# A change to a kernel

A Trainium2 kernel in raw Bass. Each change is traced through the code before it is run; then its result is given, and at the end why.

## The inputs

From the reference program:

~~~python
kernel_name = 'mk_gps_d4_gnn_r32_3acf6d'
~~~

The reference program's inputs, by name, type and shape:

~~~text
x: float32 [3125, 256]
src: int32 [50000]
dst: int32 [50000]
edge_weight: float32 [50000]
node_vec: float32 [3125]
L0_gnn_weight: float32 [256, 256]
L0_gnn_bias: float32 [256]
L0_mix_Wq: float32 [256, 256]
L0_mix_bq: float32 [256]
L0_mix_Wk: float32 [256, 256]
L0_mix_bk: float32 [256]
L0_mix_Wv: float32 [256, 256]
L0_mix_bv: float32 [256]
L0_mix_Wo: float32 [256, 256]
L0_mix_bo: float32 [256]
L0_mix_W1: float32 [256, 1024]
L0_mix_b1: float32 [1024]
L0_mix_W2: float32 [1024, 256]
L0_mix_b2: float32 [256]
L0_mix_ln1_g: float32 [256]
L0_mix_ln1_b: float32 [256]
L0_mix_ln2_g: float32 [256]
L0_mix_ln2_b: float32 [256]
L0_ffn_Wr: float32 [256, 8]
L0_ffn_br: float32 [8]
L0_ffn_W1: float32 [8, 256, 256]
L0_ffn_b1: float32 [8, 256]
L0_ffn_g1: float32 [8, 256]
L0_ffn_be1: float32 [8, 256]
L0_ffn_m1: float32 [8, 256]
L0_ffn_v1: float32 [8, 256]
L0_ffn_W2: float32 [8, 256, 256]
L0_ffn_b2: float32 [8, 256]
L0_ffn_g2: float32 [8, 256]
L0_ffn_be2: float32 [8, 256]
L0_ffn_m2: float32 [8, 256]
L0_ffn_v2: float32 [8, 256]
L0_ffn_Wo: float32 [8, 256, 256]
L0_ffn_bo: float32 [8, 256]
L1_gnn_W1: float32 [512, 256]
L1_gnn_a_src1: float32 [1, 4, 128]
L1_gnn_a_dst1: float32 [1, 4, 128]
L1_gnn_b1: float32 [512]
L1_gnn_W2: float32 [256, 512]
L1_gnn_a_src2: float32 [1, 1, 256]
L1_gnn_a_dst2: float32 [1, 1, 256]
L1_gnn_b2: float32 [256]
L1_mix_kln_weight: float32 [8, 1, 32]
L1_mix_kln_bias: float32 [8, 1, 32]
L1_mix_vln_weight: float32 [8, 1, 32]
L1_mix_vln_bias: float32 [8, 1, 32]
L1_ffn_Wr: float32 [256, 8]
L1_ffn_W1s: float32 [256, 1024]
L1_ffn_b1s: float32 [1024]
L1_ffn_W2s: float32 [1024, 256]
L1_ffn_b2s: float32 [256]
L1_ffn_W1p: float32 [8, 256, 1024]
L1_ffn_b1p: float32 [8, 1024]
L1_ffn_W2p: float32 [8, 1024, 256]
L1_ffn_b2p: float32 [8, 256]
L2_gnn_W1: float32 [256, 256]
L2_gnn_a_src1: float32 [4, 64]
L2_gnn_a_dst1: float32 [4, 64]
L2_gnn_b1: float32 [256]
L2_gnn_W2: float32 [256, 256]
L2_gnn_a_src2: float32 [1, 256]
L2_gnn_a_dst2: float32 [1, 256]
L2_gnn_b2: float32 [256]
L2_mix_t: float32 [4]
L2_mix_w_qkv: float32 [256, 384]
L2_mix_mem_kv: float32 [2, 4, 32, 4]
L2_mix_w_out: float32 [128, 256]
L2_mix_b_out: float32 [256]
L2_mix_g_out: float32 [256]
L2_mix_g_pre: float32 [256]
L2_ffn_attention_mask: float32 [8, 1, 1, 128]
L2_ffn_wr: float32 [256, 1]
L2_ffn_br: float32 [1]
L2_ffn_w1: float32 [256, 1024]
L2_ffn_b1: float32 [1024]
L2_ffn_w2: float32 [1024, 256]
L2_ffn_b2: float32 [256]
L3_gnn_gat_w: float32 [256, 256]
L3_gnn_gat_a_src: float32 [4, 64]
L3_gnn_gat_a_tgt: float32 [4, 64]
L3_gnn_gat_b: float32 [256]
L3_gnn_ln_local_g: float32 [256]
L3_gnn_ln_local_b: float32 [256]
L3_gnn_ln_global_g: float32 [256]
L3_gnn_ln_global_b: float32 [256]
L3_gnn_ln2_g: float32 [256]
L3_gnn_ln2_b: float32 [256]
L3_gnn_in_proj_w: float32 [512, 256]
L3_gnn_conv_w: float32 [256, 4]
L3_gnn_conv_b: float32 [256]
L3_gnn_x_proj_w: float32 [48, 256]
L3_gnn_dt_proj_w: float32 [256, 16]
L3_gnn_dt_proj_b: float32 [256]
L3_gnn_A_log: float32 [256, 16]
L3_gnn_D_param: float32 [256]
L3_gnn_out_proj_w: float32 [256, 256]
L3_gnn_wl: float32 [256, 256]
L3_gnn_wg: float32 [256, 256]
L3_gnn_ff1_w: float32 [512, 256]
L3_gnn_ff1_b: float32 [512]
L3_gnn_ff2_w: float32 [256, 512]
L3_gnn_ff2_b: float32 [256]
L3_mix_Wq: float32 [256, 256]
L3_mix_Wk: float32 [256, 256]
L3_mix_Wv: float32 [256, 256]
L3_mix_Wm: float32 [256, 256]
L3_mix_W1: float32 [512, 512]
L3_mix_W2: float32 [512, 256]
L3_mix_g1: float32 [256]
L3_mix_b1: float32 [256]
L3_mix_g2: float32 [256]
L3_mix_b2: float32 [256]
L3_ffn_gate_w: float32 [256, 8]
L3_ffn_gate_b: float32 [8]
L3_ffn_w1: float32 [8, 256, 1024]
L3_ffn_b1: float32 [8, 1024]
L3_ffn_w2: float32 [8, 1024, 256]
L3_ffn_b2: float32 [8, 256]
~~~

## The kernel

This version passes the check below. Parts that the changes do not touch are left out, as marked.

~~~python
from contextlib import ExitStack
import concourse.bass as bass
from concourse import mybir
from concourse.alu_op_type import AluOpType as ALU
F32 = mybir.dt.float32
BF16 = mybir.dt.bfloat16
I32 = mybir.dt.int32
ACT = mybir.ActivationFunctionType
AX = mybir.AxisListType
ts = bass.ts
N = 3125
E = 50000
# ... lines 13 to 20 left out
FE = -(-E // 128)
F = -(-FE // 4) * 4
# ... lines 23 to 26 left out
ET = NG * EB
# ... lines 28 to 49 left out
    def sem(self, name):
        s = self.nc.alloc_semaphore(f"{name}_{self.n}")
        self.sems.append(s)
        return s
# ... lines 54 to 61 left out
    def __init__(self, eng, sem, base=0):
        self.eng, self.sem, self.base, self.n = eng, sem, base, 0
# ... lines 64 to 300 left out
def rows_to_cols(nc, G, rows, M, dst, add=False):
    mo = M // 128
    with Stage(nc) as s:
        turned, out_done = [s.sem(x) for x in ("turned", "out")]
        with nc.Block() as block:
            @block.tensor
            def _(pe):
                pe.sem_inc(turned, U)
                for i in range(T // U):
                    for u in range(U):
                        pe.wait_ge(out_done, i * U + u + 1)
                        for m in range(mo):
                            mm = pe.transpose(G.PS[:, u, m * P:(m + 1) * P], rows[:, i * U + u, ts(m, 128)], G.ident[0:P, 0:P])
# ... lines 314 to 329 left out
def elu_to_cols(nc, G, rows, M, dst):
    mo = M // 128
    with Stage(nc) as s:
# ... lines 333 to 335 left out
        with nc.Block() as block:
            @block.tensor
            def _(pe):
                for t in range(T):
# ... lines 340 to 342 left out
                    for m in range(mo):
                        mm = pe.transpose(PS[:, t % 6, m * P:(m + 1) * P], rows[:, t, ts(m, 128)], G.ident[0:P, 0:P])
# ... lines 345 to 530 left out
def finish(nc, G, src, out):
    with Stage(nc) as s:
        rows = s.sb("rows", [P, T, D])
        by_row = src[:, :, 0:N].rearrange("p m (q t) -> p m q t", t=T)
        stored, turned, out_done = [s.sem(x) for x in ("stored", "turned", "out")]
        def store(eng, j):
            for i in range(j, T // U, 2):
                eng.wait_ge(out_done, (i + 1) * U)
                eng.dma_start(out.rearrange("(p t) d -> p t d", t=T)[:, i * U:(i + 1) * U, :],
                              rows[:, i * U:(i + 1) * U, :]).then_inc(stored, 16)
        with nc.Block() as block:
# ... lines 542 to 558 left out
            def _(v):
                for t in range(T):
                    v.wait_ge(turned, t + 1)
                    v.tensor_copy(rows[:, t, :], G.PS[0:P, t % 6, 0:D]).then_inc(out_done, 1)
def cols_to_rows(nc, G, src, rows, kb=KD):
    with Stage(nc) as s:
        turned, out_done = [s.sem(x) for x in ("turned", "out")]
        with nc.Block() as block:
# ... lines 567 to 576 left out
            def _(v):
                v.sem_inc(out_done, U)
                for i in range(T // U):
                    for u in range(U):
                        t = i * U + u
                        v.wait_ge(turned, U + t + 1)
                        v.tensor_copy(rows[:, ts(t, 1), :].rearrange("p a m -> p (a m)"),
# ... lines 584 to 692 left out
class Spread(Idle):
    def __init__(self, G, s, put, top, far):
        self.G, self.put, self.top, self.far = G, put, top, far
        self.rows = s.sb("token_rows", [P, T, D])
# ... lines 697 to 705 left out
    def vector_first(self, v):
        for t in range(T):
            v.wait_ge(self.turned, t + 1)
            v.tensor_copy(self.rows[:, t, :], self.G.PS[0:P, 6 + t % 2, 0:D]).then_inc(self.copied, 1)
    def gpsimd(self, pool):
        for t in range(T):
            pool.wait_ge(self.copied, t + 1)
            for a in range(self.top):
                pool.indirect_dma_start(self.far[:, :], bass.IndirectOffsetOnAxis(ap=self.put[:, t, a:a + 1], axis=0),
                                        self.rows[:, t, :], None).then_inc(self.moved, 16)
# ... lines 716 to 752 left out
def experts_ffn(nc, G, w1, b1, w2, b2, F, func, n, S, NT, tile_expert):
    MH, RB = F // 128, S // 128
    with Stage(nc) as s:
# ... lines 756 to 764 left out
        rows = lambda of, t: of[ts(t, S), :].rearrange("(a p) d -> p a d", p=128)
        expert = lambda eng, t: t if tile_expert is None else eng.value_load(tile_expert[0:1, ts(t, 1)], min_val=0, max_val=n - 1)
        with nc.Block() as block:
            @block.sync
            def _(sp):
                sp.sem_inc(freed, 2)
                for i in range(NT // 2):
                    for j in range(2):
# ... lines 773 to 775 left out
                        sp.dma_start(X[j][:, :, :], rows(G.slots, t)).then_inc(loaded[j], 16)
# ... lines 777 to 846 left out
            def _(pool):
                for i in range(NT // 2):
                    for j in range(2):
                        t = i * 2 + j
                        pool.wait_ge(y_done, 2 + (t + 1) * RB)
                        pool.dma_start(rows(G.results, t), Y[j][:, :, :]).then_inc(stored[j], 16)
# ... lines 853 to 867 left out
def routed_ffn(nc, G, I, wr, br, experts, n, top, func, S, shared=None):
# ... lines 869 to 893 left out
def bn_ffn(nc, G, I, out, n_exp=8):
# ... lines 895 to 981 left out
                    c(v.tensor_tensor(SH[:, l, :], SH[:, l, :], a("be"), ALU.add))
# ... lines 983 to 1120 left out
def outer_sums(nc, G, Kr, Vr, dst, ksum=None, kb=KD, extra=None, scale=1.0):
    with Stage(nc) as s:
        Z = s.sb("Z", [P, 128])
        S = s.sb("S", [128, kb])
# ... lines 1125 to 1209 left out
def key_value_sums(nc, G, wk, wv, bk, bv, kv, ksum):
    V0, RS = D, 4
    with Stage(nc) as s:
# ... lines 1213 to 1216 left out
        S = s.sb("S", [128, KD])
# ... lines 1218 to 1410 left out
                    pe.matmul(G.PS[:, 1, 0:HID], G.ones[:, :], tr[:, :], start=True, stop=True).then_inc(turned, 1)
                @block.scalar
                def _(act):
                    act.wait_ge(ready, 3)
                    act.activation(R[:, :, 0:HID], R[:, :, 0:HID], ACT.Exp).then_inc(exp_done, 1)
                    act.activation(K, K, ACT.Exp).then_inc(exp_done, 1)
                    act.activation(mem[:, 0, :], mem[:, 0, :], ACT.Exp).then_inc(exp_done, 1)
            outer_sums(nc, G, R[:, :, HID:2 * HID], R[:, :, 2 * HID:3 * HID], ctxm, sums, kb=1,
                       extra=(mem[:, 0, :], mem[:, 1, :]))
            def divide(c, v):
                c(v.tensor_reduce(part[:, :], sums[:, 0, :], AX.X, ALU.max))
                c(v.reciprocal(part[:, :], part[:, :]))
                c(v.tensor_scalar(ctxm[:, 0, :], ctxm[:, 0, :], part[:, 0:1], None, ALU.mult))
                c(v.memset(q[:, :, N:NC], 0.0))
            vec_steps(nc, divide)
            rows_to_cols(nc, G, R[:, :, 0:HID], HID, q)
        attend_cols(nc, G, q, ctxm, None, q, kb=1)
        y = xr
        dense_cols(nc, G, q, 1, p("w_out"), KD, y, bias=G.vec("L2_mix_b_out"))
        rms_cols(nc, G, y, G.xT, G.vec("L2_mix_g_out"), add=G.xT)
        add_cols(nc, flat3(G.xT), flat3(G.xn))
def mix3(nc, G, I):
    p = lambda n: I["L3_mix_" + n]
    with Stage(nc) as s:
        q = s.sb("q", [128, KD, NC])
        linear_attention(nc, G, p("Wq"), p("Wk"), p("Wv"), None, None, None, q)
        cat = s.sb("cat", [128, 4, NC])
        msg = cat[:, 2:4, :]
        dense_cols(nc, G, q, KD, p("Wm"), KD, msg)
        norm_cols(nc, G, msg, msg, gain=G.vec("L3_mix_g1"), shift=G.vec("L3_mix_b1"))
        copy_cols(nc, cat[:, 0:2, :], G.xn[:, :, :])
        ffn(nc, G, cat, 4, p("W1"), G.zero, p("W2"), G.zero, 512, ACT.Relu, q, base=False)
        norm_cols(nc, G, q, G.xT, gain=G.vec("L3_mix_g2"), shift=G.vec("L3_mix_b2"), add=G.xT)
        add_cols(nc, flat3(G.xT), flat3(G.xn))
class ScoreWeights:
    def __init__(self, G, I, s):
        p = lambda n: I[n]
        flat3a, flat2a = lambda n: p(n).rearrange("a h c -> (a h c)"), lambda n: p(n).rearrange("h c -> (h c)")
        self.G = G
        self.layers = [(p("L1_gnn_W1"), 2, 512, 4, flat3a("L1_gnn_a_src1"), flat3a("L1_gnn_a_dst1")),
                       (p("L1_gnn_W2"), 4, D, 1, flat3a("L1_gnn_a_src2"), flat3a("L1_gnn_a_dst2")),
                       (p("L2_gnn_W1_T"), 2, D, 4, flat2a("L2_gnn_a_src1"), flat2a("L2_gnn_a_dst1")),
                       (p("L2_gnn_W2_T"), 2, D, 1, flat2a("L2_gnn_a_src2"), flat2a("L2_gnn_a_dst2")),
                       (p("L3_gnn_gat_w"), 2, D, 4, flat2a("L3_gnn_gat_a_src"), flat2a("L3_gnn_gat_a_tgt"))]
        self.A = [s.sb(f"A{i}", [128, W // 128, 2 * H]) for i, (_, _, W, H, _, _) in enumerate(self.layers)]
        self.Wt = [s.sb(f"Wt{i}", [128, W // 128, kc * 128]) for i, (_, kc, W, _, _, _) in enumerate(self.layers)]
        self.O = [s.sb(f"O{i}", [128, kc, 2 * H]) for i, (_, kc, _, H, _, _) in enumerate(self.layers)]
        self.zeroed, self.mm_done, self.copied, self.stored = [s.sem("score_" + x) for x in ("zeroed", "mm", "copied", "stored")]
        self.loaded = [s.sem(f"score_loaded{i}") for i in range(len(self.layers))]
    def gpsimd(self, pool):
        for a in self.A:
            pool.memset(a[:, :, :], 0.0).then_inc(self.zeroed, 1)
    def load(self, act):
        for i, (wt, _, W, H, a_src, a_dst) in enumerate(self.layers):
            act.dma_start(self.Wt[i][:, :, :], wt.rearrange("(c p) k -> p c k", p=128)).then_inc(self.loaded[i], 16)
            act.wait_ge(self.zeroed, i + 1)
            m = min(W // H, 128)
            for j, a in enumerate((a_src, a_dst)):
                for r in range(0, W, m):
                    h, p0 = r // (W // H), r % 128
                    act.dma_start(self.A[i][p0:p0 + m, r // 128, j * H + h:j * H + h + 1],
                                  a[r:r + m].rearrange("(p a) -> p a", a=1)).then_inc(self.loaded[i], 16)
    def tensor(self, pe):
        for i, (_, kc, W, H, _, _) in enumerate(self.layers):
            pe.wait_ge(self.loaded[i], 16 * (1 + 2 * (W // min(W // H, 128))))
            for k in range(kc):
                for c in range(W // 128):
                    mm = pe.matmul(self.G.PS[:, 3, i * 32 + k * 2 * H:i * 32 + (k + 1) * 2 * H], self.Wt[i][:, c, ts(k, 128)], self.A[i][:, c, :],
                                   start=(c == 0), stop=(c == W // 128 - 1))
            mm.then_inc(self.mm_done, 1)
    def vector(self, v):
        for i, (_, kc, _, H, _, _) in enumerate(self.layers):
            v.wait_ge(self.mm_done, len(self.layers))
            v.tensor_copy(self.O[i][:, :, :], self.G.PS[:, 3, i * 32:i * 32 + kc * 2 * H].rearrange("p (k h) -> p k h", k=kc)).then_inc(self.copied, 1)
    def sync(self, sp):
        for i, (_, kc, _, H, _, _) in enumerate(self.layers):
            sp.wait_ge(self.copied, i + 1)
            sp.dma_start(self.G.wa[i].rearrange("(k p) h -> p k h", p=128), self.O[i][:, :, :]).then_inc(self.stored, 16)
        sp.wait_ge(self.stored, 16 * len(self.layers))
class Scatter(Idle):
# ... lines 1491 to 1505 stand in the diff
    MAGIC = 12582912.0
    NBATCH, NQ, GB = F // FB, F // 4, FB // 4
    with Stage(nc) as s:
        raw, val = s.sb("raw", [128, 2, 4, 128], I32), s.sb("val", [128, 2, 4, 128])
        col, hi, lo = [s.sb(x, [128, 2, F]) for x in ("col", "hi", "lo")]
        rows, fill = scatter.rows, s.sb("fill", [128, ET, 4], I32)
        oh = [s.sb(f"oh{j}", [128, FB, P], BF16) for j in range(2)]
        oh_hi, src_hi = s.sb("oh_hi", [128, F, T], BF16), [s.sb(f"src_hi{j}", [128, FB, T], BF16) for j in range(2)]
        dst_lo, src_lo = [s.sb(x, [128, 2, 4, P], BF16) for x in ("dst_lo", "src_lo")]
        ohT = [s.sb(f"ohT{j}", [P, 4, 128]) for j in range(2)]
        cnt = s.sb("cnt", [P, 3, 5, T])
        tot, ends, base_b = [s.sb(x, [128, T]) for x in ("tot", "ends", "base_b")]
        tot_i = s.sb("tot_i", [128, T], I32)
        batch_i, batch_no, bucket_f = s.sb("batch_i", [1, NG], I32), s.sb("batch_no", [1, NG]), s.sb("bucket_f", [1, NG])
        ranks, base, place = [s.sb(x, [128, F]) for x in ("ranks", "base", "place")]
        place_i, tile_i = scatter.place, s.sb("tile_i", [128, FB], I32)
        low_f, tile_f = s.sb("low_f", [128, FB]), s.sb("tile_f", [128, FB])
        near, lo_b = [s.sb(f"near{j}", [128, 512]) for j in range(4)], s.sb("lo_b", [128, 2, F], BF16)
        near_got, row_stored = [s.sem(f"near{j}") for j in range(4)], s.sem("row_stored")
        junk, junk2 = s.sb("junk", [128, 4, 128]), s.sb("junk2", [128, 4, T])
        late = s.sb("late", [128, 2])
        spare_i, spare, bad, none = s.sb("spare_i", [P, T], I32), s.sb("spare", [P, T]), s.sb("bad", [P, T]), s.sb("none", [P, T])
        start0 = s.sb("start0", [P, T])
        low_i = s.sb("low_i", [P, T], I32)
        made, loaded, filled, turned, steps, hot, tallied, deg, summed = [s.sem(x) for x in (
            "made", "loaded", "filled", "turned", "steps", "hot", "tallied", "deg", "summed")]
        hotT_mm, hotT_out, cnt_made, ranked, looked, based, dst_hot, src_hot, counted, src_done, placed = [s.sem(x) for x in (
            "hotT_mm", "hotT_out", "cnt_made", "ranked", "looked", "based", "dst_hot", "src_hot", "counted", "src_done",
            "placed")]
        src_hi_made, place_steps = s.sem("src_hi_made"), s.sem("place_steps")
        chosen = s.sem("chosen")
        vectors, cleared, nothing_made = [s.sem(x) for x in ("vectors", "cleared", "nothing")]
        nothing = s.sb("nothing", [128, 4 * D])
        scores = ScoreWeights(G, I, s)
        PS = G.PS
        with nc.Block() as block:
            @block.sync
            def _(sp):
                sp.wait_ge(made, 1)
                for j, name in enumerate(("src", "dst")):
                    whole = 128 * 128 * 3
                    sp.dma_start(raw[:, j, 0:3, :], I[name][0:whole].rearrange("(g r p) -> r g p", r=128, p=128)).then_inc(loaded, 16)
                    sp.dma_start(raw[0:6, j, 3, :], I[name][whole:whole + 768].rearrange("(r p) -> r p", p=128)).then_inc(loaded, 16)
                    sp.dma_start(raw[6:7, j, 3, 0:E - whole - 768],
                                 I[name][whole + 768:E].rearrange("(r p) -> r p", r=1)).then_inc(loaded, 16)
                sp.wait_ge(steps, 1)
                whole = 128 * 128 * 3
                sp.dma_start(G.dst_row[0:whole].rearrange("(g r p) -> r g p", r=128, p=128), val[:, 1, 0:3, :]).then_inc(row_stored, 16)
                sp.dma_start(G.dst_row[whole:F * 128].rearrange("(r p) -> r p", p=128), val[0:F - 384, 1, 3, :]).then_inc(row_stored, 16)
                sp.dma_start(G.noise[:, :], I["node_vec"].rearrange("(t p) -> p t", p=P)).then_inc(vectors, 16)
                for i, name in enumerate(VECTORS):
                    sp.dma_start(G.vectors[:, i, :], blocks(I[name])).then_inc(vectors, 16)
                for name in SMALL:
                    flat = I[name] if len(I[name].shape) == 1 else I[name].rearrange("e f -> (e f)")
                    sp.dma_start(G.small(name), blocks(flat)).then_inc(vectors, 16)
                sp.wait_ge(made, 3)
                sp.dma_start(G.sorted[0:ET * 128, :].rearrange("(p j) w -> p j w", p=128), fill[:, :, :]).then_inc(filled, 16)
                sp.wait_ge(row_stored, 32)
                sp.wait_ge(nothing_made, 1)
                for r in range(0, 24 * 384, 512):
                    sp.dma_start(G.slots[r:r + 512, :].rearrange("(p a) d -> p (a d)", p=128), nothing[:, :]).then_inc(cleared, 16)
                sp.dma_start(G.gate[0:8, N:NC], G.zero[0:8, 0:NC - N]).then_inc(cleared, 16)
                n_fills = 0
                for h in (1, 4):
                    w = (ET + T) * h
                    for a in range(0, w, CW):
                        b = min(a + CW, w)
                        sp.dma_start(G.fills[h].rearrange("(p j) h -> p (j h)", p=128)[:, a:b], G.zero[:, 0:b - a]).then_inc(cleared, 16)
                        n_fills += 1
                for q in range(NQ):
                    if q >= 4:
                        sp.wait_ge(ranked, q - 3)
                    sp.dma_start(near[q % 4][:, :], over(G.dst_row[512 * q:512 * q + 512], 128)).then_inc(near_got[q % 4], 16)
                sp.wait_ge(vectors, 16 * (len(VECTORS) + len(SMALL) + 1))
                scores.sync(sp)
                sp.wait_ge(cleared, 16 * (19 + n_fills))
            @block.gpsimd
            def _(pool):
                pool.memset(raw[:, :, :, :], N).then_inc(made, 1)
                scores.gpsimd(pool)
# ... lines 1586 to 1657 left out
            def _(v):
# ... lines 1659 to 1671 left out
                for k in range(NBATCH):
# ... lines 1673 to 1676 left out
                    if k == 0:
                        c(v.memset(rows[:, :, :], 0))
                        c(v.tensor_copy(rows[:, :, 0], col[:, 0, :]))
                        c(v.tensor_copy(rows[:, :, 1:2].bitcast(F32).rearrange("p f a -> p (f a)"), col[:, 1, :]))
                        c(v.tensor_copy(rows[:, :, 2:3].bitcast(F32).rearrange("p f a -> p (f a)"), lo[:, 1, :]))
# ... lines 1682 to 1875 left out
def edge_weights(nc, G, AL, H, TW, loops, everywhere, sums, spare=None):
# ... lines 1877 to 1879 left out
    with Stage(nc) as s:
# ... lines 1881 to 1896 left out
        split, hot, gathered, taken, summed, steps, dmoved, dgot, dload, zturned, tail, ready, rows_done, exp_done, back, out = [
            s.sem(x) for x in ("split", "hot", "gathered", "taken", "summed", "steps", "dmoved", "dgot", "dload", "zturned", "tail",
                               "ready", "rows", "exp", "back", "out")]
# ... lines 1900 to 1905 left out
        with nc.Block() as block:
# ... lines 1907 to 1922 left out
            def _(sp):
                def rows(k):
# ... lines 1925 to 1934 left out
                rows(0)
                rows(1)
                for k in range(NQ // 2):
                    if k + 2 < NQ // 2:
                        rows(k + 2)
# ... lines 1940 to 2042 left out
                    c(v.tensor_tensor(z, PS[0:TT, 4 + g, 0:H * 128].rearrange("p (h q) -> p h q", h=H), L[:, g, :, :], ALU.add))
                    c(v.scalar_tensor_tensor(out=z, in0=z, scalar=0.2, in1=z, op0=ALU.mult, op1=ALU.max))
                    if everywhere:
                        c(v.tensor_tensor(z, z, G.pad[:, g, :].unsqueeze(1).to_broadcast([TT, H, 128]), ALU.add))
                        return
                    for h in range(H):
                        ins = v.tensor_tensor_scan(L[:, g, h, :], G.edge_of[:, g, 0:128], Z[:, g, h, :], NEG, ALU.add, ALU.max)
                    c(ins)
                    for h in range(H):
                        ins = v.tensor_tensor_scan(B[:, g, h, ::-1], G.edge_of[:, g, 1:129][:, ::-1], L[:, g, h, ::-1], NEG, ALU.add, ALU.max)
                    c(ins)
                for n in range(NQ + 1):
                    if n < NQ and (H == 1 or n % 2 == 0):
                        if n >= 3:
                            v.wait_ge(gathered, n - 2)
                        v.wait_ge(got[(n // 2) % RR], 16 * (n // 2 // RR + 1))
                        v.tensor_scalar(hotT[n % 3][:, :], rowb[(n // 2) % RR][:, 512 * (n % 2):512 * (n % 2) + 512], G.pidx[0:P, :], None,
                                        ALU.is_equal).then_inc(hot, 1)
                    if n >= 2:
                        total(n - 2)
                    if n >= 1:
                        take(n - 1)
                    for g in chunk_at.get(n, []) if n < NQ else []:
                        chunk(g)
                total(NQ - 1)
                for g in chunk_at.get(NQ, []):
                    chunk(g)
                if everywhere:
                    c(v.tensor_reduce(one[:, :], flat(Z), AX.X, ALU.max))
                    v.sem_inc(ready, 1)
                    v.wait_ge(rows_done, 1)
                    c(v.tensor_reduce(top[:, :], PS[0:1, 0, 0:TT], AX.X, ALU.max))
                    v.sem_inc(ready, 1)
                    v.wait_ge(rows_done, 2)
                    c(v.tensor_copy(wide[:, :], PS[0:TT, 1, 0:1]))
                    v.tensor_scalar(flat(Z), flat(Z), wide[:, :], None, ALU.subtract).then_inc(tail, 1)
                    return
                v.sem_inc(ready, 1)
                c(v.memset(rowI[:, :, :], NEG))
                v.wait_ge(rows_done, 1)
                c(v.tensor_tensor_scan(rowF[:, 0, :], G.gates[0:H, 0, :], PS[0:H, 0, 0:ET], NEG, ALU.add, ALU.max))
                c(v.tensor_tensor_scan(rowF[:, 1, ::-1], G.gates[0:H, 1, ::-1], PS[0:H, 1, 0:ET][:, ::-1], NEG, ALU.add, ALU.max))
                c(v.tensor_tensor(rowI[:, 0, 1:ET], rowF[:, 0, 0:ET - 1], G.cont[0:H, 1:ET], ALU.add))
                c(v.tensor_tensor(rowI[:, 1, 0:ET - 1], rowF[:, 1, 1:ET], G.cont[0:H, 1:ET], ALU.add))
                v.sem_inc(ready, 1)
                v.wait_ge(rows_done, 2)
                c(v.tensor_copy(sc[:, :, :, :], PS[0:TT, 2, 0:2 * CT * H].rearrange("p (a c h) -> p a c h", a=2, c=CT)))
                for j, mask in enumerate((G.in_first, G.in_last)):
                    for g in range(CT):
                        for h in range(H):
                            ins = v.scalar_tensor_tensor(out=B[:, g, h, :], in0=mask[:, g, :], scalar=sc[:, j, g, h:h + 1],
                                                         in1=B[:, g, h, :], op0=ALU.add, op1=ALU.max)
                    c(ins)
                if loops:
                    c(v.tensor_tensor(flat(Z), flat(Z), flat(B), ALU.subtract))
                    for g in range(CT):
                        ins = v.tensor_tensor(B[:, g, :, :], B[:, g, :, :], G.ends_run[:, g, :].unsqueeze(1).to_broadcast([TT, H, 128]),
                                              ALU.mult)
                    ins.then_inc(tail, 1)
                else:
                    v.tensor_tensor(flat(Z), flat(Z), flat(B), ALU.subtract).then_inc(tail, 1)
class EdgeSums:
    def __init__(self, G, s, table, W, H, TW, acc, slots, room=None, bank=0, banks=None, split=None, clock=True):
        self.G, self.table, self.W, self.H, self.TW, self.acc, self.slots = G, table, W, H, TW, acc, slots
        self.HT = TW.shape[2] if H else 0
        self.WH = W + self.HT
        self.wide = self.WH > 512
        self.bank, self.clock = bank, clock and not self.wide
        self.banks = banks or (3 if self.wide else 5)
        self.C = W // H if H else W
        self.split = split or (0 if H <= 1 else H // 2)
        if room is None:
            self.R = s.sb("R", [128, slots, self.WH])
        else:
            self.R = room[:, 0:slots * self.WH].rearrange("p (u w) -> p u w", u=slots)
        self.hot = [s.sb(f"hot{j}", [128, TB, P]) for j in range(HB)]
        self.got = [s.sem(f"got{j}") for j in range(slots)]
        self.summed, self.put, self.hot_done, self.tails, self.low, self.high = [s.sem("edge_" + x) for x in (
            "summed", "put", "hot", "tails", "low", "high")]
    def gather(self, pool, g):
# ... lines 2123 to 2128 stand in the diff
        eng.wait_ge(self.got[g % self.slots], 16 * (g // self.slots + 1))
    def scalar(self, act, g):
        if not self.H:
            return
        u, C = g % self.slots, self.C
        self.landed(act, g)
        for h in range(self.split, self.H):
            ins = act.activation(self.R[:, u, h * C:(h + 1) * C], self.R[:, u, h * C:(h + 1) * C], ACT.Copy, scale=self.TW[:, g, h:h + 1])
        ins.then_inc(self.high, 1)
    def one_hots(self, v, b):
        if b >= HB:
            v.wait_ge(self.summed, (b - HB + 1) * TB)
        v.tensor_tensor(self.hot[b % HB][:, :, :], self.G.iota[:, :].unsqueeze(1).to_broadcast([128, TB, P]),
                        self.G.edges[:, b * TB:(b + 1) * TB, 2:3].bitcast(F32).to_broadcast([128, TB, P]),
                        ALU.is_equal).then_inc(self.hot_done, 1)
    def scale(self, v, b):
        if not self.H:
            return
        g, n = b * TB, self.split
        u = g % self.slots
        if g >= self.slots:
            v.wait_ge(self.summed, g + TB - self.slots)
        v.tensor_copy(self.R[:, u:u + TB, self.W:self.WH], self.TW[:, g:g + TB, :]).then_inc(self.tails, 1)
        if n:
            for j in range(TB):
                self.landed(v, g + j)
            r = self.R[:, u:u + TB, 0:n * self.C].rearrange("p t (h c) -> p t h c", h=n)
            v.tensor_tensor(r, r, self.TW[:, g:g + TB, 0:n].unsqueeze(3).to_broadcast([128, TB, n, self.C]), ALU.mult).then_inc(self.low, 1)
    def targets(self, nc, b):
        _, blocks_of = nc.values_load_multi_w_load_instructions(
            self.G.bucket[0:1, ts(b, TB)], engines=[mybir.EngineType.DVE], min_val=0, max_val=T - 1,
            skip_runtime_bounds_check_because="a count of at most T - 1 comparisons that hold")
        return blocks_of
    def add(self, v, g, b):
        k = g % self.banks
        v.wait_ge(self.summed, g + 1)
        if g:
            v.wait_ge(self.put, g)
        to = self.acc[:, ts(b, 1), 0:self.WH].rearrange("p a w -> p (a w)")
        if self.wide:
            to = to.rearrange("p (a w) -> p a w", a=2)
            v.tensor_tensor(to, to, self.G.PS[0:P, 2 * k:2 * k + 2, 0:self.WH // 2], ALU.add).then_inc(self.put, 1)
        else:
            v.tensor_tensor(to, to, self.G.PS[0:P, self.bank + k, 0:self.WH], ALU.add).then_inc(self.put, 1)
    def tensor(self, pe, g):
        u, k, half, b = g % self.slots, g % self.banks, self.WH // 2, g // TB
        hot = self.hot[b % HB][:, g % TB, :]
        pe.wait_ge(self.hot_done, b + 1)
        if self.H:
            pe.wait_ge(self.tails, b + 1)
            pe.wait_ge(self.high, g + 1)
        if self.split:
            pe.wait_ge(self.low, b + 1)
        if not self.H:
            self.landed(pe, g)
        if g >= self.banks:
            pe.wait_ge(self.put, g - self.banks + 1)
        if self.wide:
            for a in range(2):
                mm = pe.matmul(self.G.PS[0:P, 2 * k + a, 0:half], hot, self.R[:, u, a * half:(a + 1) * half], start=True, stop=True)
        else:
            mm = pe.matmul(self.G.PS[0:P, self.bank + k, 0:self.WH], hot, self.R[:, u, :], start=True, stop=True)
        mm.then_inc(self.summed, 1)
        if self.clock:
            keep_clock(pe, self.G)
def keep_clock(pe, G):
    pe.matmul(G.PS[:, 6, 0:4 * P], G.ident_b[:, :], G.iota_b[:, :].unsqueeze(1).to_broadcast([128, 4, P]), start=True, stop=True)
def aggregate(nc, G, sums, early=0, own=None, ranking=None):
    NB = ET // TB
    with Stage(nc) as s:
        own_here = s.sem("own")
        with nc.Block() as block:
            @block.sync
            def _(sp):
                if ranking:
                    ranking.sync(sp)
                if own is not None:
                    sp.dma_start(own[:, :, :], sums.table.rearrange("(t p) d -> p t d", p=P)).then_inc(own_here, 16)
                    sp.wait_ge(own_here, 16)
            @block.gpsimd
# ... lines 2209 to 2415 left out
        to = dst[:, :, 0:N].rearrange("p m (q t) -> p m q t", t=T)
# ... lines 2417 to 2466 left out
def gather_to_cols(nc, G, far, index, dst):
    with Stage(nc) as s:
        rows = s.sb("rows", [P, T, D])
        got = [s.sem(f"got{i}") for i in range(T // U)]
        turned, out_done = s.sem("turned"), s.sem("out")
        with nc.Block() as block:
            @block.gpsimd
            def _(pool):
                for t in range(T):
                    pool.indirect_dma_start(rows[:, t, :], None, far[:, :],
                                            bass.IndirectOffsetOnAxis(ap=index[:, t:t + 1], axis=0)).then_inc(got[t // U], 16)
            @block.tensor
            def _(pe):
                for t in range(T):
# ... lines 2481 to 2484 left out
                    for m in range(KD):
                        mm = pe.transpose(G.PS[:, t % 6, m * P:(m + 1) * P], rows[:, t, ts(m, 128)], G.ident[0:P, 0:P])
# ... lines 2487 to 2766 left out
def gnn3(nc, G, I):
    p = lambda n: I["L3_gnn_" + n]
    S, R = 16, 16
# ... lines 2770 to 2852 left out
        G.blockmask, G.before, G.upto = sb("blockmask", [128, 128]), sb("before", [P, P]), sb("upto", [P, P])
        G.after = sb("after", [128, 128])
# ... lines 2855 to 2934 left out
~~~

## The check

Each version is built for the chip and then run in the instruction-level simulator with its race detector on. The run must end, and the outputs must be finite and agree with the reference within bounds. A version can fail by a data race, a semaphore race, a deadlock, NaN or inf, wrong values, a read of memory that it has not written, or a refusal by the build. The simulator fills memory that was never written with NaN and refuses most reads of bytes that still belong to an earlier tile.

## Change 1, to the kernel above

~~~diff
--- before.py
+++ after.py
@@ -1491,15 +1491,18 @@
     def __init__(self, G, s, later):
         self.G, self.now = G, FE - later
         self.rows, self.place = s.sb("edge_rows", [128, F, 4], I32), s.sb("edge_place", [128, F], I32)
-        self.scattered, self.fetched = s.sem("scattered"), s.sem("fetched")
+        self.scattered, self.fetched = [s.sem(f"scattered{j}") for j in range(2)], s.sem("fetched")
     def send(self, pool, f):
+        if f >= 2:
+            pool.wait_ge(self.scattered[f % 2], 16 * (f // 2))
         pool.indirect_dma_start(self.G.sorted[:, :], bass.IndirectOffsetOnAxis(ap=self.place[:, f:f + 1], axis=0),
-                                self.rows[:, f, :], None).then_inc(self.scattered, 16)
+                                self.rows[:, f, :], None).then_inc(self.scattered[f % 2], 16)
     def gpsimd(self, pool):
         for f in range(self.now, FE):
             self.send(pool, f)
     def sync(self, sp):
-        sp.wait_ge(self.scattered, 16 * FE)
+        for j in range(2):
+            sp.wait_ge(self.scattered[j], 16 * len(range(j, FE, 2)))
         sp.dma_start(self.G.edges[:, :, :], self.G.sorted[0:ET * 128, :].rearrange("(p j) w -> p j w", p=128)).then_inc(self.fetched, 16)
         sp.wait_ge(self.fetched, 16)
 def sort_edges(nc, G, I, scatter):
@@ -2123,6 +2126,8 @@
         u = g % self.slots
         if g >= self.slots:
             pool.wait_ge(self.summed, g - self.slots + 1)
+        if g >= 2:
+            self.landed(pool, g - 2)
         pool.indirect_dma_start(self.R[:, u, 0:self.W], None, self.table[:, :],
                                 bass.IndirectOffsetOnAxis(ap=self.G.edges[:, g, 0:1], axis=0)).then_inc(self.got[u], 16)
     def landed(self, eng, g):
~~~

### Trace

1. The diff, in order.
 - `Scatter.__init__`: `scattered` becomes a list of two semaphores, `scattered0` and `scattered1`; `fetched` stays single.
 - `Scatter.send`: for `f >= 2`, Pool waits for `scattered[f % 2]` at `16 * (f // 2)`, and the scatter of column `f` increments `scattered[f % 2]`.
 - `Scatter.sync`: one wait becomes two, one per parity.
 - `EdgeSums.gather`: for `g >= 2`, Pool calls `self.landed(pool, g - 2)`, a wait on `got[(g - 2) % slots]`.
 - No buffer, bank, shape or DMA operand changes.

2. Constructor. The right side is a tuple of a list and one semaphore, so it unpacks into two names. `Scatter` gains one semaphore. The Trainium skill's overview gives 256 per NeuronCore; the peak live number cannot be formed from the printed lines, but growth is one. Every printed use of `self.scattered` now carries an index.

3. Does the wait in `send` ask for more than has been issued? For f=0 and f=1 there is no wait. For f=2 it is `scattered[0] >= 16`, and column 0 was sent. For f=3, `scattered[1] >= 16`, from column 1. For f=200, `scattered[0] >= 1600`, and columns 0, 2, ..., 198 are 100 sends. FE = ceil(50000/128) = 391, so the last is f=390: `scattered[0] >= 3120`, with columns 0 to 388 giving 195 sends. Each threshold equals exactly what same-parity sends before it provide, given ascending calls.

4. Are the calls ascending across the split? `gpsimd` sends `self.now` to 390, with `self.now = FE - later`. The calls for the earlier columns are left out in `sort_edges`. The final total of the passing version, `16 * FE`, needs 391 sends in all, so the earlier part supplies the columns below `now`. Their exact order is not printed. The semaphores belong to the object made in the outer stage `s`, so counts carry from the first block to the later one.

5. Can another increment meet a wait in `send`? The DMA page of the Trainium skill warns that two DMAs in flight on one semaphore can fill a threshold before the older has landed. Here column f+2 of the same parity is issued only after column f has brought its full 16. At most one DMA is in flight per semaphore, so each threshold has a single set of increments behind it.

6. `sync` counts. `range(0, 391, 2)` has 196 entries, giving 3136; `range(1, 391, 2)` has 195, giving 3120. Together they are 6256 = 16 * 391, the former total. Both must be met before `G.sorted` is read into `G.edges`, so every scatter has landed. The last even send is f=390 and the last odd f=389; neither final threshold exceeds the supply.

7. Can Pool block itself in `send`? Its new wait depends only on DMAs it issued earlier. The DMA page states that DMA engines do not wait on semaphores, only the issuing sequencer does. Those transfers finish without further Pool instructions, so the wait delays Pool without joining a cycle.

8. `gather`: g=0 and g=1 are unchanged. With 8 slots as an illustration, g=2 waits `got[0] >= 16` from gather 0; g=9 waits `got[7] >= 16` from gather 7; g=10 waits `got[0] >= 32` from gather 8. Generally gather x is the (x // slots + 1)-th on its slot, and `landed` asks for 16 times that.

9. Could a later gather on the same slot confuse the wait? The next user of slot `(g-2) % slots` is g-2+slots. For slots of at least 2 that is g or later, and it is issued after this wait. A single slot would let gather g-1 share the semaphore, but `scale` writes `R[:, u:u + TB]` and the passing code needs TB slots at once. TB is not printed, though `blocks_of` and `hot` treat it as a group of several tiles.

10. Is there a cycle with the consumers? Pool first waits `summed >= g - slots + 1`, as before, then on its own gather g-2. PE's sum g needs gather g, and with split heads the other gathers of its batch of TB; `gather` itself waits only for sum g - slots and gather g-2. Both indices in these waits fall strictly, so the new wait closes no cycle. The multiple waiters on `got` do not consume it.

11. Early gathers use the same `EdgeSums` and its semaphores. Where they are issued is left out, but cumulative counts on one Pool queue keep the arithmetic of step 8.

12. Weighing. The riskiest new places are the per-parity totals ahead of the `G.sorted` read and the wait on gather g-2. The first closes with `16 * len(range(j, FE, 2))`, the second with the existing count in `landed`. What remains is unprinted call order and the semaphore budget. The forecast is a pass, with less overlap among the indirect DMAs.

Verdict before the run: it passes the check (chance of passing: 92 in 100).

### Result

The version passed the check. It also gave the right result on a Trainium2 chip.

## Why change 1 passed

A near version failed with a semaphore race:

~~~text
SemaphoreRace: Pool (I-610) waits for semaphore $100 scattered_3 >= 16, which can be met by Pool (I-604) (incremented it to 16) and also by Pool (I-607) (incremented it to 32): on hardware the wait may pass after either.
~~~

From that version to this one:

~~~diff
--- before.py
+++ after.py
@@ -1492,15 +1492,16 @@
         self.G, self.now = G, FE - later
         self.rows, self.place = s.sb("edge_rows", [128, F, 4], I32), s.sb("edge_place", [128, F], I32)
-        self.scattered, self.fetched = s.sem("scattered"), s.sem("fetched")
+        self.scattered, self.fetched = [s.sem(f"scattered{j}") for j in range(2)], s.sem("fetched")
     def send(self, pool, f):
         if f >= 2:
-            pool.wait_ge(self.scattered, 16 * (f - 1))
+            pool.wait_ge(self.scattered[f % 2], 16 * (f // 2))
         pool.indirect_dma_start(self.G.sorted[:, :], bass.IndirectOffsetOnAxis(ap=self.place[:, f:f + 1], axis=0),
-                                self.rows[:, f, :], None).then_inc(self.scattered, 16)
+                                self.rows[:, f, :], None).then_inc(self.scattered[f % 2], 16)
     def gpsimd(self, pool):
         for f in range(self.now, FE):
             self.send(pool, f)
     def sync(self, sp):
-        sp.wait_ge(self.scattered, 16 * FE)
+        for j in range(2):
+            sp.wait_ge(self.scattered[j], 16 * len(range(j, FE, 2)))
         sp.dma_start(self.G.edges[:, :, :], self.G.sorted[0:ET * 128, :].rearrange("(p j) w -> p j w", p=128)).then_inc(self.fetched, 16)
         sp.wait_ge(self.fetched, 16)
~~~

The easiest place to break is the wait in `send`, which lets two scatters be in flight. `self.scattered[f % 2]` keeps it right. Column 2 waits for 16 on `scattered0`, where only column 0 has been sent; column 390 waits for 3120, the sum of 195 earlier even columns. Each semaphore has at most one scatter in flight, so a threshold means that its particular scatter has landed.

The near version used one semaphore with `16 * (f - 1)`. At `f = 2` it waited for 16 with columns 0 and 1 both issued. The message shows that: the wait I-610 on `scattered_3 >= 16` can be met by I-604 or by I-607, likely those two sends. The rule comes from the message, and the Trainium skill's DMA page agrees: completions of a later DMA on a shared semaphore can fill the count for an earlier one.

The old single semaphore was safe without the wait in `send`, because its printed wait, `16 * FE`, asked for the full total. Here `sync` asks for 3136 and 3120, together 6256 = 16 * 391. In `gather`, `landed(pool, g - 2)` waits on the per-slot `got`; slot reuse comes no earlier than gather `g` when there are at least two slots.

The trace in hindsight. The forecast was right. Step 5 decided it: one scatter in flight per semaphore leaves each threshold a single set of increments, which is what the near version lacked. Recounted, 1600, 3120, 3136 and 6256 hold. Step 4 rested on the left-out sends below `now`, step 9 on the unprinted values of `TB` and `slots`, step 11 on the left-out calls of `gather`, and step 2 left the semaphore budget open. The pass settles that the build finds enough semaphores and that the hidden calls fit the waits without a race or hang in the simulator; the separate chip run gave the right result.

To carry over. When a wait is added to limit how many DMAs are in flight, check that every increment of its semaphore that the wait does not count is ordered after the wait or after the increments that it counts, and that the final wait sums every semaphore after a split.
